# A change to a kernel

A Trainium2 kernel in raw Bass. Each change is traced through the code before it is run; then its result is given, and at the end why.

## The inputs

From the reference program:

~~~python
kernel_name = 'mk_early_fusion_embed_d1_tok_img768_r4_56ce98'
~~~

The reference program's inputs, by name, type and shape:

~~~text
x: float32 [8, 3, 96, 96]
x_txt: int32 [8, 128]
mask_BS_i1_0: int32 [8, 128]
L0_tok_conv_w: float32 [192, 3, 16, 16]
L0_tok_conv_b: float32 [192]
L0_tok_pos_table: float32 [1024, 192]
L0_txt_emb_word: float32 [8000, 192]
L0_txt_emb_pos: float32 [1024, 192]
L0_txt_emb_ln_s: float32 [192]
L0_txt_emb_ln_b: float32 [192]
L0_txt_Wq: float32 [4, 192, 192]
L0_txt_bq: float32 [4, 192]
L0_txt_Wk: float32 [4, 192, 192]
L0_txt_bk: float32 [4, 192]
L0_txt_Wv: float32 [4, 192, 192]
L0_txt_bv: float32 [4, 192]
L0_txt_Wo: float32 [4, 192, 192]
L0_txt_bo: float32 [4, 192]
L0_txt_ln1_s: float32 [4, 192]
L0_txt_ln1_b: float32 [4, 192]
L0_txt_W1: float32 [4, 192, 768]
L0_txt_b1: float32 [4, 768]
L0_txt_W2: float32 [4, 768, 192]
L0_txt_b2: float32 [4, 192]
L0_txt_ln2_s: float32 [4, 192]
L0_txt_ln2_b: float32 [4, 192]
L0_attn_w_q: float32 [192, 192]
L0_attn_w_k: float32 [192, 192]
L0_attn_w_v: float32 [192, 192]
L0_attn_w_o: float32 [192, 192]
L0_attn_b_o: float32 [192]
L0_ffn_in_weight: float32 [768, 192]
L0_ffn_in_bias: float32 [768]
L0_ffn_out_weight: float32 [768, 192]
~~~

## The kernel

This version passes the check below. Parts that the changes do not touch are left out, as marked.

~~~python
from contextlib import ExitStack
import numpy as np
import concourse.bass as bass
from concourse import mybir
F32 = mybir.dt.float32
F32R = mybir.dt.float32r
I32 = mybir.dt.int32
U32 = mybir.dt.uint32
ALU = mybir.AluOpType
ACT = mybir.ActivationFunctionType
AX_X = mybir.AxisListType.X
B, T, D, H, HD, L, FF = 8, 128, 192, 12, 16, 4, 768
# ... lines 13 to 15 left out
NH = N // 2
KT, KD = 2, 96
HG, R, PADH = 3, 4, 32
QKP = HG * R * PADH
FC = FF // 128
# ... lines 21 to 23 left out
PAIRS = B // 2
STEPS = L * PAIRS
# ... lines 26 to 32 left out
TS = 6
JG, JR = 4, 3
JS = 2 * JG
def program(nc, a_, out):
    ctx = ExitStack()
    with ctx:
        def sb(name, shape, dt=F32):
            return ctx.enter_context(nc.sbuf_tensor(name, shape, dt))
        def sem(name):
            return ctx.enter_context(nc.semaphore(name))
# ... lines 43 to 45 left out
        qkv_dram = [nc.dram_tensor(f"{n}_dram", (B, N * D), F32, kind="Internal").ap() for n in "qkv"]
        ident = sb("ident", [128, 128])
        ones_row = sb("ones_row", [1, 128])
        neg_half = sb("neg_half", [128, 2])
        eps = sb("eps", [128, 2, 2])
        table = sb("table", [1, 1])
        tick = sb("tick", [128, 1])
        wqkv = sb("wqkv", [KD + 1, KT, 2 * QKP + D])
        wo = sb("wo", [KD + 1, KT, D])
        w1 = sb("w1", [KD + 1, KT, FF])
# ... lines 56 to 59 left out
        jwqkv = sb("jwqkv", [KD, KT, 3 * D])
        jwo = sb("jwo", [KD + 1, KT, D])
        jw1 = sb("jw1", [KD + 1, KT, FF])
# ... lines 63 to 78 left out
        hid = sb("hid", [128, STEPS + PAIRS, 2, D])
# ... lines 80 to 87 left out
        hT = sb("hT", [KD + 1, KT, 2 * T])
# ... lines 89 to 94 left out
        ps = [sb(f"ps{i}", [128, R, T]) for i in range(TS)]
# ... lines 96 to 101 left out
        aT = sb("aT", [KD + 1, KT, 2 * T])
# ... lines 103 to 108 left out
        h1T = sb("h1T", [KD + 1, KT, 2 * T])
# ... lines 110 to 116 left out
        xmv = [sb(f"xmv{i}", [NH, 2, 2]) for i in range(2)]
        xve = [sb(f"xve{i}", [NH, 2]) for i in range(2)]
        xrs = [sb(f"xrs{i}", [NH, 2]) for i in range(2)]
        xn = [sb(f"xn{i}", [NH, 2, D]) for i in range(2)]
        xT = [sb(f"xT{i}", [KD, KT, 2 * NH]) for i in range(2)]
        qkv = [sb(f"qkv{i}", [NH, 2, D]) for i in range(6)]
# ... lines 123 to 142 left out
        bank = [ctx.enter_context(nc.psum_tensor(f"bank{i}", [128, 512], F32)) for i in range(8)]
        S_BANK, T_BANK, O_BANK, M_BANK = bank[0:2], bank[2:4], bank[4], bank[5:8]
# ... lines 145 to 148 left out
        JQKV_AT = [M_BANK[i] for i in (2, 0, 1, 2, 0, 1)]
        s_ids, s_embtab, s_mask, s_patches, s_conv, s_const = (sem(f"s_{n}_loaded") for n in (
            "ids", "embtab", "mask", "patches", "conv", "const"))
        s_jw = sem("s_joint_weights_loaded")
        s_words = sems("s_words_loaded", PAIRS)
# ... lines 154 to 169 left out
        s_score, s_masked, s_max, s_centred, s_prob, s_pT_ps, s_pT, s_pv = (sem(f"s_{n}") for n in (
            "score", "masked", "max", "centred", "prob", "pT_psum", "pT", "pv"))
        def group(s, i):
            return TS * s + i + 1
        s_norm = sems("s_norm", 3)
        s_att, s_aT_ps, s_aT, s_wo_ps = sem("s_att"), sem("s_aT_psum"), sem("s_aT"), sem("s_wo_psum")
        s_z = sems("s_z", 2)
        s_st, s_mv, s_ve, s_rs = sems("s_stats", 2), sems("s_mean_var", 2), sems("s_var_eps", 2), sems("s_rstd", 2)
        s_scl = sems("s_scaled", 2)
        s_h1, s_h1b, s_h1T_ps, s_h1T = sem("s_h1"), sem("s_h1_with_bias"), sem("s_h1T_psum"), sem("s_h1T")
        s_up, s_gelu, s_down = sems("s_up_psum", 3), sems("s_gelu", 3), sem("s_down_psum")
        s_x = sem("s_x_loaded")
        s_xn, s_xT_ps, s_xT = sems("s_xn", 2), sems("s_xT_psum", 2), sems("s_xT", 2)
        s_xst, s_xmv, s_xve, s_xrs = sems("s_xst", 2), sems("s_xmv", 2), sems("s_xve", 2), sems("s_xrs", 2)
        s_qkv_ps, s_qkv_sb = sem("s_qkv_psum"), sem("s_qkv_sbuf")
        def sixth(n, i):
            return 6 * n + i + 1
        s_qkv_stored = sems("s_qkv_stored", 6)
        s_heads = [sem(f"s_{n}_heads_loaded") for n in "qkv"]
        s_stored = sem("s_result_stored")
        j_qdup, j_kdup, j_va = sem("j_q_doubled"), sem("j_k_doubled"), sem("j_values")
        j_qT_ps, j_kT_ps, j_qh, j_qT, j_kh, j_kl = (sem(f"j_{n}") for n in (
# ... lines 192 to 206 left out
        def _(sp):
# ... lines 208 to 213 left out
            weights = (("wqkv", s_qk_ps), ("wo", s_wo_ps), ("ln1", s_h1), ("w1", s_up[2]), ("w2", s_z[1]), ("ln2", s_hid))
            before = {"ln2": PAIRS, "w2": 1}
            each = {"wqkv": HG}
            def load(name, l):
# ... lines 218 to 220 left out
                elif name in ("ln1", "ln2"):
                    src = a_[name][bass.ds(l, 1)].rearrange("o a d -> (o a) d").partition_broadcast(128)
                    sp.dma_start({"ln1": ln1, "ln2": ln2}[name][:], src).then_inc(dma_w[name], 16)
                else:
                    dst = {"wqkv": wqkv, "wo": wo, "w1": w1}[name]
                    sp.dma_start(dst[:], a_[name][bass.ds(l, 1)].rearrange("o p k d -> (o p) k d")).then_inc(dma_w[name], 16)
# ... lines 227 to 234 left out
            for name, _ in weights:
                sp.wait_ge(dma_w[name], 32 if name == "w2" else 16)
                sp.sem_inc(ok_w[name], PAIRS)
            sp.dma_start(jwqkv[:], a_["jwqkv"]).then_inc(s_jw, 16)
            sp.dma_start(jwo[:], a_["jwo"]).then_inc(s_jw, 16)
            sp.dma_start(jw1[:], a_["jw1"]).then_inc(s_jw, 16)
            sp.dma_start(jw2[:], a_["jw2"].rearrange("(c p) d -> p c d", p=128)).then_inc(s_jw, 16)
# ... lines 242 to 246 left out
            with sp.Fori(1, L) as l:
                for name, last_use in weights:
                    sp.wait_ge(last_use, PAIRS * each.get(name, 1) * l + before.get(name, 0))
                    load(name, l)
                    sp.wait_ge(dma_w[name], (l + 1) * (32 if name == "w2" else 16))
                    sp.sem_inc(ok_w[name], PAIRS)
            def to_joined(p):
# ... lines 254 to 257 left out
                for b in (2 * p, 2 * p + 1):
                    sp.dma_start(x[:, b], joined[b].rearrange("(p u) d -> p u d", u=2)).then_inc(s_x, 16)
                sp.wait_ge(s_x, 32 * p + 32)
            def store_qkv(p):
                for u in range(2):
                    for j in range(3):
                        sp.wait_ge(s_qkv_sb, sixth(p, 3 * u + j))
                        sp.dma_start(qkv_dram[j][2 * p + u].rearrange("(p c) -> p c", c=2 * D),
                                     qkv[3 * u + j][:].rearrange("p u d -> p (u d)")).then_inc(s_qkv_stored[3 * u + j], 16)
# ... lines 267 to 273 left out
            for i in range(3):
                sp.wait_ge(s_qkv_stored[i], 16)
            sp.wait_ge(s_z[0], STEPS)
# ... lines 277 to 279 left out
            for i in range(3, 6):
                sp.wait_ge(s_qkv_stored[i], 16)
# ... lines 282 to 290 left out
            for i in range(6):
                sp.wait_ge(s_qkv_stored[i], 16 * PAIRS)
# ... lines 293 to 302 left out
        def _(pool):
# ... lines 304 to 309 left out
            def e_rstd_of(p):
                pool.wait_ge(s_e[2], p + 1)
                g.tensor_scalar(e_var[:, 2 * p:2 * p + 2], e_mv[:, 2 * p:2 * p + 2, 1], EPS_TXT, None, ALU.add).then_inc(s_evar, 1)
                pool.wait_ge(s_evar, p + 1)
                g.tensor_tensor(e_rstd[:, 2 * p:2 * p + 2], e_var[:, 2 * p:2 * p + 2], neg_half[:, 0:2], ALU.pow).then_inc(s_erstd, 1)
# ... lines 315 to 319 left out
            def rstd(which, done):
                pool.wait_ge(s_mv[which], done)
                g.tensor_tensor(ve[which][:], mv[which][:, :, 1], eps[:, 0, :], ALU.add).then_inc(s_ve[which], 1)
                pool.wait_ge(s_ve[which], done)
                g.tensor_tensor(rs[which][:], ve[which][:], neg_half[:, 0:2], ALU.pow).then_inc(s_rs[which], 1)
            def centre_steps(s, lo, hi):
                for i in range(lo, hi):
                    hg, u = i // 2, i % 2
                    pool.wait_ge(s_max, group(s, i))
                    m = mx[:, u, R * hg:R * hg + R].unsqueeze(2).to_broadcast([128, R, T])
                    g.tensor_tensor(ps[i][:], ps[i][:], m, ALU.subtract).then_inc(s_centred, 1)
            def with_bias(y):
                pool.wait_ge(s_h1, y + 1)
# ... lines 333 to 338 stand in the diff
                    e_rstd_of(2)
                else:
                    rstd(0, s)
# ... lines 342 to 347 stand in the diff
                if not first:
                    with_bias(s - 1)
                if not last:
                    centre_steps(s + 1, 0, 2)
                if not last and (not isinstance(s, int) or s + 2 < STEPS):
# ... lines 353 to 355 left out
            g.memset(eps[:, 0, :], EPS_TXT)
            g.memset(eps[:, 1, :], EPS_JOINT)
            g.memset(neg_half[:], -0.5).then_inc(s_pset, 1)
# ... lines 359 to 373 left out
            g.memset(jva[:], 1.0)
            centre_steps(0, 0, 2)
            step(0, first=True)
            step(1, second=True)
# ... lines 378 to 395 stand in the diff
                for j, (pad, done, used) in enumerate(((qpad, j_qdup, j_qT_ps), (kpad, j_kdup, j_kT_ps))):
                    pool.wait_ge(s_heads[j], 16 * b + 16)
                    if not first:
                        pool.wait_ge(used, 2 * b)
                    for u in range(2):
                        twice = raw[j][:, :, u, :].unsqueeze(2).to_broadcast([NH, H, 2, HD])
                        i = g.tensor_tensor(pad[:, u], twice, zeros[:].unsqueeze(1).unsqueeze(1).to_broadcast([NH, H, 2, HD]), ALU.add)
                    i.then_inc(done, 1)
            def values(b, first):
# ... lines 405 to 407 left out
                g.tensor_tensor(jva[:, :, :, 0:HD].rearrange("p u h d -> p h u d"), raw[2],
                                zeros[:].unsqueeze(1).unsqueeze(1).to_broadcast([NH, H, 2, HD]), ALU.add).then_inc(j_va, 1)
            def j_rstd(y):
                pool.wait_ge(j_mv, y + 1)
                g.tensor_tensor(xve[0][:], xmv[0][:, :, 1], eps[0:NH, 1, :], ALU.add).then_inc(j_ve, 1)
                pool.wait_ge(j_ve, y + 1)
                g.tensor_tensor(xrs[0][:], xve[0][:], neg_half[0:NH, 0:2], ALU.pow).then_inc(j_rs, 1)
            doubled(0, True)
            values(0, True)
            x_rstd(2)
            rstd(1, STEPS)
            x_rstd(3)
            doubled(1, False)
            values(1, False)
            def keep_z(y, first=False):
                pool.wait_ge(j_out, y + 1)
                pool.wait_ge(j_z1, y + 1)
                g.tensor_tensor(jz2[:], jz1[:], zeros[:, 0:1].unsqueeze(1).to_broadcast([NH, 2, D]), ALU.add).then_inc(j_z2, 1)
# ... lines 426 to 435 left out
        def _(act):
            a = nc.scalar
            def qk_high(s, hg, first):
                act.wait_ge(s_qk_ps, qk(s, hg))
                if not first:
                    act.wait_ge(s_score, group(s - 1, 2 * hg + 1))
                ps_ = M_BANK[qk_bank(s, hg)]
                a.activation(q_hi[:, hg, :], ps_[:, 0:2 * T], ACT.Copy)
                for r in range(R):
                    rows_ = slice(PADH * r, PADH * r + PADH)
                    i = a.activation(k_hi[rows_, hg, :, r, :], ps_[rows_, 2 * T:4 * T].rearrange("p (u t) -> p u t", u=2), ACT.Copy)
                i.then_inc(s_kh, 1)
            def values(s, first):
                act.wait_ge(s_v_ps, s + 1)
                if not first:
                    act.wait_ge(s_pv, group(s - 1, TS - 1))
                a.activation(va[:, :, :, 0:HD], M_BANK[2][:, 0:2 * D].rearrange("p (u h d) -> p u h d", u=2, h=H), ACT.Copy).then_inc(s_va, 1)
            def transposed_attention(y, first):
# ... lines 454 to 456 left out
                a.activation(aT[0:KD, :, :], M_BANK[1][0:KD, :].rearrange("p (k t) -> p k t", k=KT), ACT.Copy).then_inc(s_aT, 1)
            def gelu(y, c, first=False):
                act.wait_ge(s_up[c], y + 1)
                if c == 0 and not first:
                    act.wait_ge(s_down, y)
                a.activation(f[:, 2 * c:2 * c + 2, :], M_BANK[UP_AT[c]][:, :].rearrange("p (c t) -> p c t", c=2), ACT.Gelu).then_inc(s_gelu[c], 1)
            def prob(s, i):
                act.wait_ge(s_centred, group(s, i))
                a.activation(ps[i][:], ps[i][:], ACT.Exp, scale=SCALE).then_inc(s_prob, 1)
            def prob_T(s, i, first):
                act.wait_ge(s_pT_ps, group(s, i))
                if i >= 2:
                    act.wait_ge(s_pv, group(s, i - 2))
# ... lines 470 to 482 stand in the diff
                prob_T(s, 2, first)
                prob(s, 4)
                prob_T(s, 3, first)
                prob(s, 5)
                if not first:
                    gelu(s - 1, 0, second)
                if not last:
                    qk_high(s + 1, 0, False)
                prob_T(s, 4, first)
                if not first:
                    gelu(s - 1, 1)
                if not last:
                    qk_high(s + 1, 1, False)
                prob_T(s, 5, first)
                if not first:
                    gelu(s - 1, 2)
# ... lines 499 to 504 stand in the diff
                rest = mask[:].rearrange("p (l q) u t -> p l (q u) t", l=L)[:, layers]
                a.activation(rest, mask0[:].unsqueeze(1).to_broadcast([128, layers.stop - layers.start, B, T]), ACT.Copy).then_inc(s_mask_ok, 1)
            act.wait_ge(s_vset, 1)
            qk_high(0, 0, True)
# ... lines 509 to 513 left out
            values(0, True)
            masks(slice(1, L))
            step(0, True)
            step(1, False, second=True)
            with act.Fori(2, STEPS - 1) as s:
# ... lines 519 to 535 stand in the diff
                    act.wait_ge(j_wo_ps, y)
                a.activation(jaT[0:KD, :, :], M_BANK[0][0:KD, 0:4 * NH].rearrange("p (k t) -> p k t", k=KT), ACT.Copy).then_inc(j_aT, 1)
            def j_q_high(b, first):
                for c in range(2):
                    act.wait_ge(j_qT_ps, half_of(b, c))
                    if c == 0 and not first:
                        act.wait_ge(j_score, nth(b - 1, JS - 1))
                    a.activation(jq_hi[:, 2 * c:2 * c + 2, :], M_BANK[JQ_AT[c]][0:JR * PADH, 0:4 * NH].rearrange("p (g t) -> p g t", g=2),
                                 ACT.Copy).then_inc(j_qh, 1)
            def j_k_high(b, c):
                act.wait_ge(j_kT_ps, half_of(b, c))
                for r in range(JR):
                    rows_ = slice(PADH * r, PADH * r + PADH)
                    i = a.activation(jk_hi[rows_, 2 * c:2 * c + 2, r, :], M_BANK[JK_AT[c]][rows_, 0:4 * NH].rearrange("p (g t) -> p g t", g=2), ACT.Copy)
# ... lines 550 to 553 left out
            def j_prob_T(b, i, first):
# ... lines 555 to 557 left out
                a.activation(jpT[i % 2], T_BANK[i % 2][0:NH, 0:JR * 2 * NH].rearrange("p (r k t) -> p r k t", r=JR, k=2), ACT.Copy).then_inc(j_pT, 1)
            def j_gelu_of(y, c, first=False):
# ... lines 560 to 562 left out
                a.activation(jf[:, 3 * c:3 * c + 3, :], M_BANK[JUP_AT[c]][:, 0:6 * NH].rearrange("p (c t) -> p c t", c=3), ACT.Gelu).then_inc(j_gelu[c], 1)
            def j_step(b, first, second=False, last=False):
# ... lines 565 to 575 left out
                if first:
                    qkv_out(3, 0, 3, at=JQKV_AT)
                j_prob_T(b, 4, first)
                j_prob(b, 6)
                if first:
                    qkv_out(3, 3, 6, at=JQKV_AT)
# ... lines 582 to 597 left out
            qkv_out(2, 0, 3)
# ... lines 599 to 601 left out
            qkv_out(2, 3, 6)
# ... lines 603 to 612 left out
        def _(dve):
            v = nc.vector
            v.memset(ones_row[:], 1.0).then_inc(s_z[1], 1)
# ... lines 616 to 619 left out
            v.tensor_tensor(ids_up[:], ids[:], ids_low[:], ALU.add).then_inc(s_ids_step, 1)
# ... lines 621 to 627 left out
            def embed_sum(p):
                two = slice(2 * p, 2 * p + 2)
                dve.wait_ge(s_words[p], 32)
                v.tensor_tensor(words[:, two, :], words[:, two, :], emb_pos[:].unsqueeze(1).to_broadcast([T, 2, D]), ALU.add).then_inc(s_e[0], 1)
# ... lines 632 to 639 left out
            def embed_norm(p):
# ... lines 641 to 646 left out
                for b in (2 * p, 2 * p + 1):
                    i = v.scalar_tensor_tensor(hid[:, p, b % 2, :], words[:, b, :], e_rstd[:, b:b + 1], emb_ln[:, 1, :], ALU.mult, ALU.add)
# ... lines 649 to 655 left out
            def hT_copy(s, first):
# ... lines 657 to 659 left out
                v.tensor_copy(hT[0:KD, :, :], M_BANK[2][0:KD, :].rearrange("p (k t) -> p k t", k=KT)).then_inc(s_hT, 1)
            def qk_split(s, hg):
                ps_ = M_BANK[qk_bank(s, hg)]
                dve.wait_ge(s_kh, qk(s, hg))
                v.scalar_tensor_tensor(qT[:, hg, :], q_hi[:, hg, :].bitcast(F32), low_rows[:, 0:1], ps_[:, 0:2 * T], ALU.mult, ALU.add)
# ... lines 665 to 669 left out
            def mask_and_max(s, i, first):
                hg, u = i // 2, i % 2
                dve.wait_ge(s_score, group(s, i))
                if not first:
                    dve.wait_ge(s_pT_ps, group(s - 1, i))
                m = mask[:, bass.ds(s, 1), u, :].to_broadcast([128, R, T])
                v.tensor_tensor(ps[i][:], S_BANK[i % 2][:, :].rearrange("p (r t) -> p r t", r=R), m, ALU.add).then_inc(s_masked, 1)
                dve.wait_ge(s_masked, group(s, i))
                v.tensor_reduce(mx[:, u, R * hg:R * hg + R], ps[i][:], AX_X, ALU.max).then_inc(s_max, 1)
            def padded_keys(s):
                dve.wait_ge(s_max, group(s, TS - 1))
                v.tensor_scalar(pad_sum[:], mx[:], 0.5 * MASKED, float(PADKEYS), ALU.is_lt, ALU.mult).then_inc(s_norm[0], 1)
            def normalise(s, first):
                dve.wait_ge(s_norm[0], s + 1)
                dve.wait_ge(s_pv, group(s, TS - 1))
                o = O_BANK[:, 0:2 * H * VA].rearrange("p (u h d) -> p u h d", u=2, h=H)
                v.tensor_tensor(den[:], o[:, :, :, HD], pad_sum[:], ALU.add).then_inc(s_norm[1], 1)
# ... lines 687 to 691 left out
                v.tensor_tensor(att[:].rearrange("p u (h d) -> p (u h) d", h=H),
                                O_BANK[:, 0:2 * H * VA].rearrange("p (u h d) -> p (u h) d", u=2, h=H)[:, :, 0:HD],
                                rden[:].rearrange("p u h -> p (u h)").unsqueeze(2).to_broadcast([128, 2 * H, HD]), ALU.mult).then_inc(s_att, 1)
            def residual(w, y, ps_, other):
                v.tensor_tensor((z1, z2)[w][:], ps_[:, 0:2 * D].rearrange("p (u d) -> p u d", u=2), other, ALU.add).then_inc(s_z[w], 1)
            def stats(w, y):
                dve.wait_ge(s_z[w], y + 1 + w)
# ... lines 699 to 713 left out
            def divided_and_shifted(w, y, ln, dst, done):
# ... lines 715 to 717 left out
                for u in range(2):
                    i = v.scalar_tensor_tensor(dst(u), n_[:, u, :], rs[w][:, u:u + 1], ln[:, 1, :], ALU.mult, ALU.add)
                i.then_inc(done, 1)
            def first_sum(y):
                dve.wait_ge(s_wo_ps, y + 1)
                residual(0, y, M_BANK[2], hid[:, bass.ds(y, 1), :, :].rearrange("p o u d -> p (o u) d"))
                stats(0, y)
# ... lines 725 to 730 left out
            def h1T_copy(y, first):
# ... lines 732 to 734 left out
                v.tensor_copy(h1T[0:KD, :, :], M_BANK[1][0:KD, :].rearrange("p (k t) -> p k t", k=KT)).then_inc(s_h1T, 1)
            def second_sum(y):
                dve.wait_ge(s_down, y + 1)
                dve.wait_ge(s_h1b, y + 1)
                residual(1, y, M_BANK[0], h1b[:])
            def second_norm(y):
                centred_and_scaled(1, y, ln2)
# ... lines 742 to 750 stand in the diff
                if first:
                    embed_sum(2)
                mask_and_max(s, 4, first)
                if first:
                    embed_norm(2)
                if not first and not second:
                    second_sum(s - 2)
                if not first:
# ... lines 759 to 770 stand in the diff
                    for c in range(2):
                        dve.wait_ge(s_img_ps[c], 1)
                        v.tensor_tensor(img[:, 2 * c:2 * c + 2, :], M_BANK[c][0:IP, 0:2 * D].rearrange("p (c d) -> p c d", c=2),
                                        img_pos[:].unsqueeze(1).to_broadcast([IP, 2, D]), ALU.add).then_inc(s_img[c], 1)
                    embed_norm(3)
                if not last:
                    qk_split(s + 1, 0)
                    mask_and_max(s + 1, 0, False)
# ... lines 779 to 785 stand in the diff
            def x_stats(u, b, n):
                for h in range(2):
                    i = v.bn_stats(xst[u][:, h, :], x[:, bass.ds(b, 1), h, :].rearrange("p o d -> p (o d)"))
                i.then_inc(s_xst[u], 1)
                dve.wait_ge(s_xst[u], n + 1)
                v.memset(tick[:], 0.0)
                for h in range(2):
                    i = v.bn_aggr(xmv[u][:, h, :], xst[u][:, h, :])
                i.then_inc(s_xmv[u], 1)
            def x_apply(u, b, n, first):
                dve.wait_ge(s_xmv[u], n + 1)
                dve.wait_ge(s_xrs[u], n + 1)
                if not first:
                    dve.wait_ge(s_xT_ps[u], n)
                for h in range(2):
                    i = v.tensor_scalar(xn[u][:, h, :], x[:, bass.ds(b, 1), h, :].rearrange("p o d -> p (o d)"),
                                        xmv[u][:, h, 0:1], xrs[u][:, h:h + 1], ALU.subtract, ALU.mult)
                i.then_inc(s_xn[u], 1)
            def x_T(u, n, first, src=None):
                dve.wait_ge(s_xT_ps[u], n + 1)
                if not first:
                    dve.wait_ge(s_qkv_ps, sixth(n - 1, 3 * u + 2))
                v.tensor_copy(xT[u][:], (src or bank[u])[0:KD, 0:4 * NH].rearrange("p (k t) -> p k t", k=KT)).then_inc(s_xT[u], 1)
# ... lines 809 to 814 left out
            mask_and_max(0, 0, True)
            qk_split(0, 2)
            mask_and_max(0, 1, True)
            step(0, True)
            dve.wait_ge(s_mask_ok, 2)
# ... lines 820 to 844 stand in the diff
            for u in range(2):
                x_apply(u, 4 + u, 2, False)
            for u in range(2):
                x_T(u, 2, False)
            second_sum(STEPS - 1)
            stats(1, STEPS - 1)
            second_norm(STEPS - 1)
            def j_q_split(b):
                for c in range(2):
                    dve.wait_ge(j_qh, half_of(b, c))
                    v.scalar_tensor_tensor(jqT[:, 2 * c:2 * c + 2, :], jq_hi[:, 2 * c:2 * c + 2, :].bitcast(F32), low_rows[0:JR * PADH, 0:1],
                                           M_BANK[JQ_AT[c]][0:JR * PADH, 0:4 * NH].rearrange("p (g t) -> p g t", g=2), ALU.mult, ALU.add).then_inc(j_qT, 1)
            def j_k_split(b, c):
                dve.wait_ge(j_kh, half_of(b, c))
                for r in range(JR):
                    rows_ = slice(PADH * r, PADH * r + PADH)
                    i = v.tensor_tensor(jk_lo[rows_, 2 * c:2 * c + 2, r, :], M_BANK[JK_AT[c]][rows_, 0:4 * NH].rearrange("p (g t) -> p g t", g=2),
                                        jk_hi[rows_, 2 * c:2 * c + 2, r, :].bitcast(F32), ALU.subtract)
                i.then_inc(j_kl, 1)
            def j_centre(b, i, first):
# ... lines 865 to 870 left out
                elif not first:
# ... lines 872 to 883 left out
            def j_first_sum(y, first=False):
# ... lines 885 to 888 left out
                v.tensor_tensor(jz1[:], M_BANK[1][0:NH, 0:2 * D].rearrange("p (h d) -> p h d", h=2),
                                x[:, bass.ds(y, 1), :, :].rearrange("p o h d -> p (o h) d"), ALU.add).then_inc(j_z1, 1)
# ... lines 891 to 896 left out
                for h in range(2):
                    i = v.bn_aggr(xmv[0][:, h, :], xst[0][:, h, :])
                i.then_inc(j_mv, 1)
            def j_norm(y, first):
# ... lines 901 to 904 left out
                for h in range(2):
                    i = v.tensor_scalar(jn1[:, h, :], jz1[:, h, :], xmv[0][:, h, 0:1], xrs[0][:, h:h + 1], ALU.subtract, ALU.mult)
                i.then_inc(j_n1, 1)
            def j_x1T_copy(y, first):
# ... lines 909 to 911 left out
                v.tensor_copy(jx1T[0:KD, :, :], M_BANK[0][0:KD, 0:4 * NH].rearrange("p (k t) -> p k t", k=KT)).then_inc(j_x1T, 1)
            def j_second_sum(y, first):
# ... lines 914 to 917 left out
                v.tensor_tensor(jout[:], M_BANK[2][0:NH, 0:2 * D].rearrange("p (h d) -> p h d", h=2), jz2[:], ALU.add).then_inc(j_out, 1)
            def j_step(b, first=False, second=False, last=False):
                j_centre(b, 2, first)
                if first:
                    dve.wait_ge(s_x, 128)
                    for u in range(2):
                        x_stats(u, 6 + u, 3)
# ... lines 925 to 927 left out
                if first:
                    for u in range(2):
                        x_apply(u, 6 + u, 3, False)
# ... lines 931 to 933 left out
                if first:
                    for u in range(2):
                        x_T(u, 3, False, M_BANK[u])
# ... lines 937 to 968 left out
        def _(pe):
# ... lines 970 to 972 left out
            def embed_patches(c):
# ... lines 974 to 977 left out
                o = M_BANK[c // 2][0:IP, (c % 2) * D:(c % 2 + 1) * D]
# ... lines 979 to 983 left out
            def transposed(src, dst, n, done):
                for k in range(KT):
                    for u in range(2):
                        i = t.transpose(dst[0:KD, (2 * k + u) * n:(2 * k + u + 1) * n], src[:, u, k * KD:(k + 1) * KD], ident[0:n, 0:n])
                i.then_inc(done, 1)
            def kdim(k):
                return KD + k
            def project_in(s, y=None):
# ... lines 992 to 995 left out
                if y is not None:
                    pe.wait_ge(s_z[0], y + 1)
                transposed(hid[:, 0] if isinstance(s, int) and s == 0 else pair_in, M_BANK[2], T, s_hT_ps)
            def project_qk(s, hg, y=None):
# ... lines 1000 to 1004 left out
                if hg == 0 and y is not None:
                    pe.wait_ge(s_h1T, y + 1)
                if hg == 1 and y is not None:
                    pe.wait_ge(s_gelu[0], y + 1)
                for j in range(2):
                    c = j * QKP + hg * 128
                    for k in range(KT):
                        i = t.matmul(M_BANK[qk_bank(s, hg)][:, j * 2 * T:(j + 1) * 2 * T], wqkv[0:kdim(k), k, c:c + 128],
                                     hT[0:kdim(k), k, :], start=(k == 0), stop=(k == 1))
                i.then_inc(s_qk_ps, 1)
            def project_v(s, y=None):
                if y is not None:
                    pe.wait_ge(s_gelu[1], y + 1)
                for u in range(2):
                    for k in range(KT):
                        i = t.matmul(M_BANK[2][:, u * D:(u + 1) * D], hT[0:kdim(k), k, u * T:(u + 1) * T],
                                     wqkv[0:kdim(k), k, 2 * QKP:2 * QKP + D], start=(k == 0), stop=(k == 1))
                i.then_inc(s_v_ps, 1)
            def score(s, i, first):
# ... lines 1024 to 1026 left out
                if i >= 2:
                    pe.wait_ge(s_masked, group(s, i - 2))
                elif not first:
                    pe.wait_ge(s_masked, group(s - 1, i + TS - 2))
# ... lines 1031 to 1034 left out
            def transpose_probs(s, i):
                pe.wait_ge(s_prob, group(s, i))
# ... lines 1037 to 1039 left out
            def weigh(s, i, first):
                hg, u = i // 2, i % 2
                if i == 0:
                    pe.wait_ge(s_va, s + 1)
                    if not first:
                        pe.wait_ge(s_att, s)
                pe.wait_ge(s_pT, group(s, i))
# ... lines 1047 to 1050 left out
            def transpose_attention(y):
                pe.wait_ge(s_att, y + 1)
                if isinstance(y, int) and y == 0:
                    pe.wait_ge(s_qk, qk(1, 0))
                else:
                    pe.wait_ge(s_gelu[2], y)
                transposed(att, M_BANK[1], T, s_aT_ps)
            def project_out(y, last=False):
# ... lines 1059 to 1062 left out
                for u in range(2):
                    for k in range(KT):
                        i = t.matmul(M_BANK[2][:, u * D:(u + 1) * D], aT[0:kdim(k), k, u * T:(u + 1) * T], wo[0:kdim(k), k, :],
                                     start=(k == 0), stop=(k == 1))
                i.then_inc(s_wo_ps, 1)
            def mlp_in(y):
                pe.wait_ge(s_h1, y + 1)
                transposed(h1, M_BANK[1], T, s_h1T_ps)
            def mlp_up(y, c, s=None):
                if c == 0:
                    pe.wait_ge(s_h1T, y + 1)
                    pe.wait_ge(ok_w["w1"], y + 1)
                    pe.wait_ge(s_z[1], y + 1)
# ... lines 1076 to 1079 left out
                for q in range(2):
                    m = 2 * c + q
                    for k in range(KT):
                        i = t.matmul(M_BANK[UP_AT[c]][:, q * 2 * T:(q + 1) * 2 * T], w1[0:kdim(k), k, m * 128:(m + 1) * 128],
                                     h1T[0:kdim(k), k, :], start=(k == 0), stop=(k == 1))
                i.then_inc(s_up[c], 1)
            def mlp_down(y, u):
                if u == 0:
                    for c in range(3):
                        pe.wait_ge(s_gelu[c], y + 1)
                    pe.wait_ge(ok_w["w2"], y + 1)
                    if isinstance(y, int) and y >= STEPS - 2:
                        pass
                    else:
                        pe.wait_ge(s_qk, qk(y + 2, 2))
                for c in range(FC):
# ... lines 1096 to 1101 stand in the diff
                if y is not None:
                    transpose_attention(y)
                score(s, 2, first)
                transpose_probs(s, 0)
                score(s, 3, first)
# ... lines 1107 to 1118 left out
                if first:
                    embed_patches(1)
                if z is not None:
                    mlp_down(z, 1)
                if y is not None:
# ... lines 1124 to 1129 stand in the diff
                transpose_probs(s, 3)
                if first:
                    embed_patches(3)
# ... lines 1133 to 1144 stand in the diff
                if not last:
                    score(s + 1, 0, False)
                transpose_probs(s, 5)
# ... lines 1148 to 1153 stand in the diff
                    pe.wait_ge(s_qk, qk(s + 1, 1))
                    project_qk(s + 1, 2)
            project_in(0)
            for hg in range(HG):
                project_qk(0, hg)
            score(0, 0, True)
            score(0, 1, True)
            pe.wait_ge(s_qk, qk(0, 2))
            project_v(0)
            step(0, first=True)
            step(1, second=True)
# ... lines 1165 to 1211 stand in the diff
                pe.wait_ge(j_qdup, b + 1)
                if isinstance(b, int) and b == 0:
                    pe.wait_ge(s_gelu[2], STEPS)
                    pe.wait_ge(s_z[1], STEPS + 1)
                if isinstance(b, int) and b == 1:
                    pe.wait_ge(s_qkv_sb, 6 * PAIRS)
                for c in range(2):
                    if c == 1 and z is not None:
                        pe.wait_ge(j_out, z + 2)
                    split_heads(qpad, c, M_BANK[JQ_AT[c]], j_qT_ps)
            def j_keys(b, c):
# ... lines 1223 to 1226 left out
                split_heads(kpad, c, M_BANK[JK_AT[c]], j_kT_ps)
            def split_heads(pad, c, dst, done):
                for g in range(2):
                    for h in range(2):
                        h0 = JR * (2 * c + g)
                        i = t.transpose(dst[0:JR * PADH, (2 * g + h) * NH:(2 * g + h + 1) * NH],
                                        pad[:, h, h0:h0 + JR].rearrange("p r c d -> p (r c d)"), ident[0:NH, 0:NH])
                i.then_inc(done, 1)
            def j_transpose_attention(y, first=False):
                pe.wait_ge(j_att, y + 1)
                if first:
                    pe.wait_ge(j_kl, half_of(1, 0))
                else:
                    pe.wait_ge(j_gelu[1], y)
                transposed(jatt, M_BANK[0], NH, j_aT_ps)
            def j_project_out(y, last=False):
                pe.wait_ge(j_aT, y + 1)
                if not last:
                    pe.wait_ge(j_kl, half_of(y + 1, 1))
                for h in range(2):
                    for k in range(KT):
                        i = t.matmul(M_BANK[1][0:NH, h * D:(h + 1) * D], jaT[0:kdim(k), k, h * NH:(h + 1) * NH], jwo[0:kdim(k), k, :],
                                     start=(k == 0), stop=(k == 1))
                i.then_inc(j_wo_ps, 1)
            def j_mlp_in(y):
                pe.wait_ge(j_n1, y + 1)
                transposed(jn1, M_BANK[0], NH, j_x1T_ps)
            def j_mlp_up(y, c, nxt=None):
# ... lines 1255 to 1260 left out
                elif nxt is not None:
                    pe.wait_ge(j_kl, half_of(nxt, 0))
                for q in range(3):
                    m = 3 * c + q
                    for k in range(KT):
                        i = t.matmul(M_BANK[JUP_AT[c]][:, q * 2 * NH:(q + 1) * 2 * NH], jw1[0:kdim(k), k, m * 128:(m + 1) * 128],
                                     jx1T[0:kdim(k), k, :], start=(k == 0), stop=(k == 1))
                i.then_inc(j_up[c], 1)
            def j_mlp_down(y, part):
                h, lo = part // 2, part % 2 * FC // 2
# ... lines 1271 to 1273 left out
                for c in range(lo, lo + FC // 2):
                    i = t.matmul(M_BANK[2][0:NH, h * D:(h + 1) * D], jf[:, c, h * NH:(h + 1) * NH], jw2[:, c, :],
# ... lines 1276 to 1278 left out
            def j_scores(b, i, first):
                g, half = i // 2, i % 2
                if i == 0:
                    pe.wait_ge(j_qT, half_of(b, 1))
                    pe.wait_ge(j_kl, half_of(b, 1))
                if i >= 2:
                    pe.wait_ge(j_centred, nth(b, i - 2))
                elif not first:
# ... lines 1287 to 1309 left out
            def j_step(b, first=False, second=False, last=False):
# ... lines 1311 to 1325 left out
                j_transpose_probs(b, 2)
                j_weigh(b, 1, first)
                j_scores(b, 4, first)
                if z is not None:
                    j_mlp_down(z, 2)
# ... lines 1331 to 1351 stand in the diff
                if not last:
                    j_queries(b + 1, z)
                j_transpose_probs(b, 6)
                j_weigh(b, 5, first)
                if not last:
# ... lines 1357 to 1360 left out
                j_transpose_probs(b, 7)
                j_weigh(b, 6, first)
                if not first:
                    j_mlp_up(y, 1, nxt)
                j_weigh(b, 7, first)
# ... lines 1366 to 1376 stand in the diff
            j_scores(0, 1, True)
            pe.wait_ge(s_qkv_sb, 6 * 3)
            j_step(0, first=True)
            j_step(1, second=True)
# ... lines 1381 to 1392 left out
def kernel(**inputs):
# ... lines 1394 to 1396 left out
    def tiles(w, bias=None):
        o = np.zeros((KD + 1, KT, w.shape[1]), w.dtype)
        o[0:KD] = w.reshape(KT, KD, -1).transpose(1, 0, 2)
# ... lines 1400 to 1408 left out
    at = np.searchsorted(np.arange(1 / 32, 1, 1 / 32, dtype=np.float32), np.arange(0, 1 - 1e-6, 1 / side, dtype=np.float32), side="right")
    pos_rows = g["L0_tok_pos_table"][(at[:, None] * 32 + at).reshape(-1)]
    arrays = {
# ... lines 1412 to 1430 left out
        "jwqkv": tiles(np.concatenate([g["L0_attn_w_q"].T, g["L0_attn_w_k"].T, g["L0_attn_w_v"].T], 1))[0:KD],
# ... lines 1432 to 1442 left out
~~~

## The check

Each version is built for the chip and then run in the instruction-level simulator with its race detector on. The run must end, and the outputs must be finite and agree with the reference within bounds. A version can fail by a data race, a semaphore race, a deadlock, NaN or inf, wrong values, a read of memory that it has not written, or a refusal by the build. The simulator fills memory that was never written with NaN and refuses most reads of bytes that still belong to an earlier tile.

## Change 1, to the kernel above

~~~diff
--- before.py
+++ after.py
@@ -333,6 +333,12 @@
                 pool.wait_ge(ok_w["w2"], y + 1)
                 pool.wait_ge(s_z[1], y + 1)
                 g.tensor_tensor(h1b[:], h1[:], b2[:].unsqueeze(1).to_broadcast([128, 2, D]), ALU.add).then_inc(s_h1b, 1)
+            def x_rstd(p):
+                for u in range(2):
+                    pool.wait_ge(s_xmv[u], p + 1)
+                    g.tensor_tensor(xve[u][:], xmv[u][:, :, 1], eps[0:NH, 1, :], ALU.add).then_inc(s_xve[u], 1)
+                    pool.wait_ge(s_xve[u], p + 1)
+                    g.tensor_tensor(xrs[u][:], xve[u][:], neg_half[0:NH, 0:2], ALU.pow).then_inc(s_xrs[u], 1)
             def step(s, first=False, second=False, last=False):
                 centre_steps(s, 2, 4)
                 if first:
@@ -342,6 +348,8 @@
                 centre_steps(s, 4, 5)
                 if not first and not second:
                     rstd(1, s - 1)
+                if last:
+                    x_rstd(0)
                 centre_steps(s, 5, TS)
                 if first:
                     e_rstd_of(3)
@@ -378,18 +386,11 @@
             with pool.Fori(2, STEPS - 1) as s:
                 step(s)
             step(STEPS - 1, last=True)
-            def x_rstd(p):
-                for u in range(2):
-                    pool.wait_ge(s_xmv[u], p + 1)
-                    g.tensor_tensor(xve[u][:], xmv[u][:, :, 1], eps[0:NH, 1, :], ALU.add).then_inc(s_xve[u], 1)
-                    pool.wait_ge(s_xve[u], p + 1)
-                    g.tensor_tensor(xrs[u][:], xve[u][:], neg_half[0:NH, 0:2], ALU.pow).then_inc(s_xrs[u], 1)
-            x_rstd(0)
             pool.wait_ge(s_score, group(STEPS - 1, TS - 1))
             g.memset(k_hi[:].bitcast(F32), 0.0)
             g.memset(k_lo[:].bitcast(F32), 0.0).then_inc(s_pset, 1)
+            x_rstd(1)
             rstd(0, STEPS)
-            x_rstd(1)
             rstd(1, STEPS - 1)
             with_bias(STEPS - 1)
             def doubled(b, first):
@@ -470,13 +471,19 @@
                 elif not first:
                     act.wait_ge(s_pv, group(s - 1, i + TS - 2))
                 a.activation(pT[i % 2][:], T_BANK[i % 2][:, :].rearrange("p (r t) -> p r t", r=R), ACT.Copy).then_inc(s_pT, 1)
+            def qkv_out(p, lo, hi, first=False, at=tuple(bank[2 + i % 3] for i in range(6))):
+                for i in range(lo, hi):
+                    act.wait_ge(s_qkv_ps, sixth(p, i))
+                    if not first:
+                        act.wait_ge(s_qkv_stored[i], 16 * p)
+                    a.activation(qkv[i][:], at[i][0:NH, 0:2 * D].rearrange("p (h d) -> p h d", h=2), ACT.Copy).then_inc(s_qkv_sb, 1)
             def step(s, first, second=False, last=False):
                 if not first:
                     transposed_attention(s - 1, second)
                 prob(s, 1)
+                prob_T(s, 0, first)
                 if not first:
                     qk_high(s, 2, False)
-                prob_T(s, 0, first)
                 prob(s, 2)
                 prob_T(s, 1, first)
                 prob(s, 3)
@@ -499,6 +506,8 @@
                 if not last:
                     prob(s + 1, 0)
                     values(s + 1, False)
+                else:
+                    qkv_out(0, 0, 3, True, [M_BANK[i] for i in (0, 2, 0)])
             act.wait_ge(s_z[1], 1)
             a.activation(table[:], ones_row[0:1, 0:1], ACT.Exp)
             def masks(layers):
@@ -519,17 +528,13 @@
                 step(s, False)
             step(STEPS - 1, False, last=True)
             transposed_attention(STEPS - 1, False)
-            def qkv_out(p, lo, hi, first=False, at=tuple(bank[2 + i % 3] for i in range(6))):
-                for i in range(lo, hi):
-                    act.wait_ge(s_qkv_ps, sixth(p, i))
-                    if not first:
-                        act.wait_ge(s_qkv_stored[i], 16 * p)
-                    a.activation(qkv[i][:], at[i][0:NH, 0:2 * D].rearrange("p (h d) -> p h d", h=2), ACT.Copy).then_inc(s_qkv_sb, 1)
-            qkv_out(0, 0, 6, True)
+            qkv_out(0, 3, 6, True)
             qkv_out(1, 0, 3)
-            for c in range(3):
-                gelu(STEPS - 1, c)
-            qkv_out(1, 3, 6)
+            gelu(STEPS - 1, 0)
+            gelu(STEPS - 1, 1)
+            qkv_out(1, 3, 5)
+            gelu(STEPS - 1, 2)
+            qkv_out(1, 5, 6)
             def j_transposed_attention(y, first):
                 act.wait_ge(j_aT_ps, y + 1)
                 if not first:
@@ -742,9 +747,9 @@
                 divided_and_shifted(1, y, ln2, lambda u: hid[:, bass.ds(y + PAIRS, 1), u, :].rearrange("p o d -> p (o d)"), s_hid)
             def step(s, first, second=False, last=False):
                 mask_and_max(s, 2, first)
+                mask_and_max(s, 3, first)
                 if not first:
                     qk_split(s, 2)
-                mask_and_max(s, 3, first)
                 if not first:
                     first_sum(s - 1)
                     first_norm(s - 1, second)
@@ -759,12 +764,19 @@
                     h1T_copy(s - 1, second)
                 if not first and not second:
                     stats(1, s - 2)
+                if last:
+                    dve.wait_ge(s_x, 32)
+                    for u in range(2):
+                        x_stats(u, u, 0)
                 if not last:
                     hT_copy(s + 1, False)
                 mask_and_max(s, 5, first)
                 if first:
                     embed_sum(3)
                 padded_keys(s)
+                if last:
+                    for u in range(2):
+                        x_apply(u, u, 0, True)
                 if not first and not second:
                     second_norm(s - 2)
                 if first:
@@ -779,7 +791,7 @@
                     qk_split(s + 1, 1)
                 else:
                     for u in range(2):
-                        x_stats(u, u, 0)
+                        x_T(u, 0, True, M_BANK[2 - u])
                 normalise(s, first)
                 if not last:
                     mask_and_max(s + 1, 1, False)
@@ -820,25 +832,20 @@
             step(1, False, second=True)
             with dve.Fori(2, STEPS - 1) as s:
                 step(s, False)
-            dve.wait_ge(s_x, 32)
             step(STEPS - 1, False, last=True)
-            for u in range(2):
-                x_apply(u, u, 0, True)
-            for u in range(2):
-                x_T(u, 0, True)
-            first_sum(STEPS - 1)
             dve.wait_ge(s_x, 64)
             for u in range(2):
                 x_stats(u, 2 + u, 1)
+            for u in range(2):
+                x_apply(u, 2 + u, 1, False)
+            for u in range(2):
+                x_T(u, 1, False)
+            first_sum(STEPS - 1)
             first_norm(STEPS - 1, False)
             second_sum(STEPS - 2)
             stats(1, STEPS - 2)
-            for u in range(2):
-                x_apply(u, 2 + u, 1, False)
             h1T_copy(STEPS - 1, False)
             second_norm(STEPS - 2)
-            for u in range(2):
-                x_T(u, 1, False)
             dve.wait_ge(s_x, 96)
             for u in range(2):
                 x_stats(u, 4 + u, 2)
@@ -1096,6 +1103,31 @@
                     i = t.matmul(M_BANK[0][:, u * D:(u + 1) * D], f[:, c, u * T:(u + 1) * T], w2[:, c, :], start=(c == 0), stop=(c == FC - 1))
                 if u == 1:
                     i.then_inc(s_down, 1)
+            def j_transpose(n, u, dst=None):
+                pe.wait_ge(s_xn[u], n + 1)
+                if n == 0:
+                    pe.wait_ge((s_z[0], s_h1T)[u], STEPS - 1)
+                if n == 1:
+                    pe.wait_ge(s_masked, group(STEPS - 1, TS - 2 + u))
+                transposed(xn[u], dst or bank[u], NH, s_xT_ps[u])
+            def j_project(n, u, at=bank[2:5], lo=0, hi=3):
+                pe.wait_ge(s_xT[u], n + 1)
+                if n == 0 and u == 1:
+                    pe.wait_ge(s_pT, group(STEPS - 1, TS - 1))
+                    pe.wait_ge(s_att, STEPS)
+                for j in range(lo, hi):
+                    if n == PAIRS - 1 and u == 0 and j == 0:
+                        pe.wait_ge(j_kl, 2)
+                        pe.wait_ge(s_xT[1], n + 1)
+                    if n == 0 and u == 0:
+                        pe.wait_ge(*((s_gelu[0], STEPS - 1), (s_gelu[1], STEPS - 1), (s_qkv_sb, 1))[j])
+                    elif not (n == 0 and u == 1):
+                        pe.wait_ge(s_qkv_sb, 6 * n + 3 * u + j - 2)
+                    for h in range(2):
+                        for k in range(KT):
+                            i = t.matmul(at[j][0:NH, h * D:(h + 1) * D], xT[u][:, k, h * NH:(h + 1) * NH],
+                                         jwqkv[:, k, j * D:(j + 1) * D], start=(k == 0), stop=(k == 1))
+                    i.then_inc(s_qkv_ps, 1)
             def step(s, first=False, second=False, last=False):
                 y = None if first else s - 1
                 z = None if first or second else s - 2
@@ -1124,6 +1156,8 @@
                     mlp_in(y)
                 if not last:
                     project_in(s + 1, y)
+                else:
+                    j_transpose(0, 0, M_BANK[2])
                 weigh(s, 2, first)
                 if first:
                     embed_patches(2)
@@ -1133,12 +1167,20 @@
                 nxt = None if last else s + 1
                 if y is not None:
                     mlp_up(y, 0)
+                if last:
+                    j_transpose(0, 1, M_BANK[1])
                 weigh(s, 3, first)
                 if not last:
                     project_qk(s + 1, 0, y)
                 transpose_probs(s, 4)
+                if last:
+                    pe.wait_ge(s_xT[0], 1)
+                    pe.wait_ge(s_xT[1], 1)
+                    pe.wait_ge(s_jw, 64)
                 if y is not None:
                     mlp_up(y, 1, nxt)
+                if last:
+                    j_project(0, 0, (M_BANK[0], None, None), 0, 1)
                 if not last:
                     project_qk(s + 1, 1, y)
                 weigh(s, 4, first)
@@ -1148,6 +1190,8 @@
                 if y is not None:
                     mlp_up(y, 2, nxt)
                 weigh(s, 5, first)
+                if last:
+                    j_project(0, 0, (None, M_BANK[2], M_BANK[0]), 1, 3)
                 if not last:
                     score(s + 1, 1, False)
                     project_v(s + 1, y)
@@ -1165,47 +1209,23 @@
             with pe.Fori(2, STEPS - 1) as s:
                 step(s)
             step(STEPS - 1, last=True)
-            def j_transpose(n, u, first, dst=None):
-                pe.wait_ge(s_xn[u], n + 1)
-                if first:
-                    pe.wait_ge(s_masked, group(STEPS - 1, TS - 2 + u))
-                transposed(xn[u], dst or bank[u], NH, s_xT_ps[u])
-            def j_project(n, u, first, at=bank[2:5]):
-                pe.wait_ge(s_xT[u], n + 1)
-                if first and u == 0:
-                    pe.wait_ge(s_pT, group(STEPS - 1, TS - 1))
-                    pe.wait_ge(s_att, STEPS)
-                for j in range(3):
-                    if n == PAIRS - 1:
-                        if u == 0:
-                            pe.wait_ge(j_kl, 2)
-                            pe.wait_ge(s_xT[1], n + 1)
-                    if not (first and u == 0):
-                        pe.wait_ge(s_qkv_sb, 6 * n + 3 * u + j - 2)
-                    for h in range(2):
-                        for k in range(KT):
-                            i = t.matmul(at[j][0:NH, h * D:(h + 1) * D], xT[u][:, k, h * NH:(h + 1) * NH],
-                                         jwqkv[:, k, j * D:(j + 1) * D], start=(k == 0), stop=(k == 1))
-                    i.then_inc(s_qkv_ps, 1)
-            pe.wait_ge(s_jw, 64)
             for u in range(2):
-                j_transpose(0, u, True)
+                j_transpose(1, u)
             transpose_attention(STEPS - 1)
-            j_project(0, 0, True)
+            j_project(0, 1)
+            pe.wait_ge(s_qkv_sb, 3)
             project_out(STEPS - 1, last=True)
             for u in range(2):
                 mlp_down(STEPS - 2, u)
-            j_project(0, 1, True)
+            j_project(1, 0)
             mlp_in(STEPS - 1)
             for u in range(2):
-                j_transpose(1, u, False)
+                j_transpose(2, u)
             mlp_up(STEPS - 1, 0)
             mlp_up(STEPS - 1, 1)
-            j_project(1, 0, False)
+            j_project(1, 1, lo=0, hi=2)
             mlp_up(STEPS - 1, 2)
-            j_project(1, 1, False)
-            for u in range(2):
-                j_transpose(2, u, False)
+            j_project(1, 1, lo=2, hi=3)
             for u in range(2):
                 mlp_down(STEPS - 1, u)
             def j_queries(b, z=None):
@@ -1331,21 +1351,21 @@
                 if first:
                     pe.wait_ge(j_kl, 2)
                     for u in range(2):
-                        j_transpose(PAIRS - 1, u, False, M_BANK[u])
+                        j_transpose(PAIRS - 1, u, M_BANK[u])
                 else:
                     j_mlp_in(y)
                 j_transpose_probs(b, 3)
                 j_weigh(b, 2, first)
                 j_scores(b, 5, first)
                 if first:
-                    j_project(PAIRS - 1, 0, False, JQKV_AT[0:3])
+                    j_project(PAIRS - 1, 0, JQKV_AT[0:3])
                 if z is not None:
                     j_mlp_down(z, 3)
                 j_transpose_probs(b, 4)
                 j_weigh(b, 3, first)
                 j_scores(b, 6, first)
                 if first:
-                    j_project(PAIRS - 1, 1, False, JQKV_AT[3:6])
+                    j_project(PAIRS - 1, 1, JQKV_AT[3:6])
                 j_transpose_probs(b, 5)
                 j_weigh(b, 4, first)
                 j_scores(b, 7, first)
@@ -1366,11 +1386,11 @@
                 if not last:
                     j_scores(b + 1, 0, False)
                     j_scores(b + 1, 1, False)
-            j_project(2, 0, False)
+            j_project(2, 0)
             j_queries(0)
             j_keys(0, 0)
             j_keys(0, 1)
-            j_project(2, 1, False)
+            j_project(2, 1)
             pe.wait_ge(s_xT[0], 3)
             pe.wait_ge(s_xT[1], 3)
             j_scores(0, 0, True)
~~~

### Trace

1. Hunks, in order.
- Pool: `x_rstd` is defined earlier; `x_rstd(0)` moves into the last step between `centre_steps(s, 4, 5)` and `centre_steps(s, 5, TS)`; `x_rstd(1)` moves ahead of `rstd(0, STEPS)` (xmv, xve, xrs).
- ACT: `prob_T(s, 0)` goes before `qk_high(s, 2)`; `qkv_out(0, 0, 3)` moves into the last step, reading M_BANK 0, 2, 0; the tail interleaves gelus and `qkv_out(1, ...)`.
- DVE: `mask_and_max(s, 3)` goes before `qk_split(s, 2)`; x_stats of n=0 moves earlier in the last step, and x_apply and x_T of n=0 move into it, with x_T reading M_BANK[2-u]; n=1 moves before `first_sum(STEPS-1)`.
- PE: `j_transpose` and `j_project` are rewritten with waits chosen by n; both n=0 transposes and `j_project(0, 0)` move into the last step; the tail is reordered. Later calls lose one argument.

2. Constants. STEPS = 16, so in the last step s=15, y=14, z=13. S_BANK is bank 0-1, T_BANK 2-3, O_BANK 4, M_BANK 5-7. The guards on known readers imply the uses of M: `mlp_down` and up 0 in M[0], up 1 in M[2], up 2 in M[1]. `project_v` into M[2] waits s_gelu[1], `transpose_attention` into M[1] waits s_gelu[2], and hg 1 waits s_gelu[0].

3. ACT/DVE swap in every step. Does `prob_T(s,0)` need anything that waits for `qk_high(s,2)`? PE issues transpose_attention, score 2, transpose_probs 0, score 3. Scores 2 and 3 use hg 1, so hg 2 is not needed before score 4. On DVE, mask 3 needs score 3, which needs masked(s,1), already done. Then qk_split(s,2) waits s_kh, which ACT produces after prob_T 0. `mlp_down(y, 0)` waits s_qk(y+2, 2), and no printed line places it before transpose_probs 0 or score 3. No cycle, and M[0] stays guarded by s_qk.

4. Last step, DVE. `dve.wait_ge(s_x, 32)` needs pair 0 from second_norm(12), which DVE ran in step 14. The former wait stood even before step 15. x_stats increments s_xmv to 1. Pool reaches x_rstd(0) after centre 4 and rstd(1,14); stats(1,13) precedes x_stats on DVE, so that wait is met. Pool then does centre 5. DVE mask 5 needs score 5, whose issue line is left out; score 4 and score 5 are absent from the printed later part of the step, so they precede it. x_apply waits s_xrs >= 1, provided before centre 5. No loop.

5. j_transpose(0,0) into M[2]: who read M[2] last? first_sum(14) read project_out(14), and gives s_z[0] = 15. The wait is `(s_z[0], s_h1T)[u], STEPS - 1` = 15. For u=1 into M[1], h1T_copy(14) gives s_h1T = 15. Both match. These are the same guards as project_in's `y + 1` and project_qk's `s_h1T, y + 1`.

6. x_T(0,0) reads M[2] and x_T(1,0) reads M[1], as `M_BANK[2 - u]` says. Overwriters: mlp_up(14,1) into M[2] and mlp_up(14,2) into M[1], both after `pe.wait_ge(s_xT[0], 1)` and `s_xT[1], 1`. Can that wait hang? DVE reaches x_T after x_apply and second_norm(13). PE has issued both transposes before the wait; between them are weigh 2, transpose_probs 3 and mlp_up(14,0). Weigh 2 needs pT 2, transpose_probs 3 needs prob 3, mlp_up(14,0) needs s_z[1] = 15 = the memset's 1 plus second_sum(0..13), reached earlier. ACT gets prob_T 2, prob 4, prob_T 3 and prob 5 without later PE work. transpose_probs 4 needs prob 4. Closed.

7. j_project(0,0). j=0 writes M[0] after s_gelu[0] >= 15, where gelu(14,0) read M[0]. j=1 writes M[2] after s_gelu[1] >= 15. j=2 writes M[0] again after s_qkv_sb >= 1, the ACT copy of j=0. ACT reads [M0, M2, M0], the same map. PE order is mlp_up 1, j=0, weigh 4, transpose 5, mlp_up 2, weigh 5, j=1, j=2. ACT order is gelu 0, prob_T 4, gelu 1, prob_T 5, gelu 2, qkv_out 0..2. weigh 5 needs prob_T 5, behind gelu 1 only; j=2 needs the first copy, behind gelu 2, whose mlp_up is already issued. No cycle. s_jw >= 64 precedes the first read of jwqkv.

8. PE tail. j_transpose(1,u) into bank[u] waits masked(15,4+u), the last reads of bank 0 and 1. It needs s_xn = 2, so s_x >= 64. transpose_attention(15) into M[1] waits s_gelu[2] >= 15. j_project(0,1) into banks 2-4 waits s_pT(15,5) and s_att 16, the last readers. `pe.wait_ge(s_qkv_sb, 3)` precedes project_out (M[2]) and mlp_down(14) (M[0]), covering the copies out of M[2] and M[0].

9. Is xT[1] overwritten before j_project(0,1)? x_T(1,1) waits `sixth(0, 5)` = 6; x_T(0,1) waits 3. Counts are 3 after j_project(0,0), 6 after j_project(0,1). PE reaches 6 without needing first_sum(15). Closed.

10. xmv/xrs reuse. bn_aggr for n=1 follows x_apply(0), which waited for Pool's s_xrs = 1, so Pool has read xmv. Pool rewrites xrs only after s_xmv = 2, produced after x_apply(0) on DVE. x_rstd(1) now precedes rstd(0,16); it must, since stats(0,15) comes after x_apply(1). rstd(1,15) follows rstd(0,16), in DVE's order.

11. j_project(1,0) waits s_qkv_sb 4, 5, 6, the copies out of banks 2, 3, 4. j_project(1,1) waits 7, 8 and, after mlp_up(15,2), 9. ACT: qkv_out(1,0..2) gives 7..9, gelu 0, gelu 1, copies 3 and 4, gelu 2, copy 5. PE's split (j 0-1, mlp_up 2, j 2) matches. j_project(2,0) waits 10, 11, 12.

12. j_transpose(2,u) now precedes mlp_up(15,*). It needs s_xn 3, hence s_x 96 and x_rstd(2), which sits behind doubled(0) and values(0). The heads need stored[0..2] = 16 and s_z[0] = 16. first_sum(15) needs project_out(15), issued earlier. with_bias(15) needs s_h1 16 and s_z[1] 16; mlp_down(14) is issued. second_norm(14), for s_x 96, precedes DVE's wait. No printed dependence on mlp_up(15).

13. SP order is the remaining question. If SP stored all of store_qkv(0), or waited s_z[0] = 16, before to_joined(1), then PE at j_transpose(1) would hang. Likewise store_qkv(1) before to_joined(2) would hang. The deciding call lines (267-273, 277-279, 282-290) are left out. The data of pair 1 is ready within step 15, before the six copies. Nothing printed shows the bad order.

14. Early storing: do heads now land sooner than a buffer's last use? Their load is behind `sp.wait_ge(s_z[0], STEPS)`, which implies attention 15 is finished. qkv, xn and xT are their own named tensors. The last `j_project(PAIRS - 1, 0, ...)` keeps j_kl and xT[1] waits at j=0, which cover later j.

15. Weighing. No fault in the printed lines; the residual risk is a deadlock through the unseen SP order. The riskiest new access is x_T's source in M[2]/M[1], and the two s_xT waits before mlp_up(14,1) close it. The forecast is a pass.

Verdict before the run: it passes the check (chance of passing: 82 in 100).

### Result

The version passed the check.

## Why change 1 passed

A near version deadlocked:

~~~text
DeadlockException: Deadlock detected!
simulate(): machine quiescent with 13 timeline(s) still parked — deadlock:
  Core 0: DVE waits for PL, PL waits for DVE.
  The program has branches, so an instruction said to be still to come may never run.
  Core 0: DVE is stuck at I-1808 (EventSemaphore, just before kernel.py:813): s_xrs0 (Sem204) is 1 and must be >= 2. PL I-502 (TensorTensor, kernel.py:341) would add 1, but comes 3 instructions after I-496, where PL is stuck; 2 more instructions would add to it.
[cut]
~~~

From that version to this one:

~~~diff
--- before.py
+++ after.py
@@ -390,6 +390,6 @@
             g.memset(k_hi[:].bitcast(F32), 0.0)
             g.memset(k_lo[:].bitcast(F32), 0.0).then_inc(s_pset, 1)
+            x_rstd(1)
             rstd(0, STEPS)
-            x_rstd(1)
             rstd(1, STEPS - 1)
             with_bias(STEPS - 1)
~~~

The easiest place to break is the tail handshake between DVE and Pool. DVE now runs `x_apply(u, 2 + u, 1, False)` before `first_sum(STEPS - 1)`. That apply waits `s_xrs[u]` >= 2, which only Pool's `x_rstd(1)` supplies. Pool's `rstd(0, STEPS)` waits `s_mv[0]` >= 16, and the 16th statistics come from `stats(0, y)` inside `first_sum(STEPS - 1)`, later on DVE's queue. Pool must therefore serve `x_rstd(1)` first, and this version does. The rule comes from the code: each engine meets its waits in program order, so two engines must serve their mutual handshakes in compatible orders.

The near version had `rstd(0, STEPS)` first. Its message shows DVE stuck with `s_xrs0` at 1, needing 2: the 1 is from `x_rstd(0)`, and the 2 fits n = 1. Pool is stuck at I-496, ahead of I-502, which would add the missing 1. I-496 is likely the `s_mv[0]` wait of `rstd(0, STEPS)`; the message does not name its semaphore. `x_rstd(1)` itself needs only DVE's `x_stats` of n = 1, issued before the apply, so moving it first breaks the cycle.

On a chip. No chip run of this version is shown, and a pass in the simulator leaves that open.

The trace in hindsight. The forecast was right. Step 10 decided it: `x_rstd(1)` must precede `rstd(0,16)` because `stats(0,15)` comes after `x_apply(1)` on DVE, exactly the near version's cycle.

Step 7 is false in "behind gelu 1 only": ACT's `prob_T(s, 5, first)` follows gelu 0, `prob_T` 4 and gelu 1. The cycle still does not form, since PE issues `mlp_up` 0 and 1 before weigh 5.

Step 13 rested on left-out SP calls, step 4 on the left-out place of score 5, step 3 on the left-out place of `mlp_down(z, 0)`, and step 2 inferred `UP_AT`. The pass settles that none of these stalls or races in the simulator.

To carry over. When work that waits on another engine's result is moved ahead of older work on one queue, compare both queues' order of handshakes; here `x_rstd(1)` had to move ahead of `rstd(0, STEPS)` once DVE applied n = 1 before `first_sum(STEPS - 1)`.
